# A change to a kernel

A Trainium2 kernel in raw Bass. Each change is traced through the code before it is run; then its result is given, and at the end why.

## The inputs

From the reference program:

~~~python
kernel_name = 'mk_adaln_d1_jaxref_r8_ed8d82'
~~~

The reference program's inputs, by name, type and shape:

~~~text
L0_attn_x: float32 [1, 1024, 256]
L0_attn_Wq: float32 [256, 256]
L0_attn_bq: float32 [256]
L0_attn_Wk: float32 [256, 256]
L0_attn_bk: float32 [256]
L0_attn_Wv: float32 [256, 256]
L0_attn_bv: float32 [256]
L0_attn_Wo: float32 [256, 256]
L0_attn_bo: float32 [256]
L0_attn_slopes: float32 [16]
L0_ffn_router_w: float32 [16, 256]
L0_ffn_expert_bias: float32 [16]
L0_ffn_gate_proj: float32 [16, 256, 224]
L0_ffn_up_proj: float32 [16, 256, 224]
L0_ffn_down_proj: float32 [16, 224, 256]
L0_c: float32 [1, 256]
L0_wmod: float32 [256, 1536]
~~~

## The kernel

This version passes the check below. Parts that the changes do not touch are left out, as marked.

~~~python
from contextlib import ExitStack
import numpy as np
import concourse.bass as bass
from concourse import mybir
F32 = mybir.dt.float32
BF16 = mybir.dt.bfloat16
U32 = mybir.dt.uint32
I32 = mybir.dt.int32
ALU = mybir.AluOpType
ACT = mybir.ActivationFunctionType
AX_X = mybir.AxisListType.X
P = 128
T = 1024
NT = T // P
E = 256
KE = E // P
H = 16
D = E // H
VW = D + 1
CH = 512
NCH = T // CH
TC = CH // P
LN_EPS = 1e-5
GATE_MIN = 0.25
# ... lines 25 to 27 left out
R_QK = 6 * D
R_AL = 6 * TC
R_M = 3
R_ALL = R_QK + R_AL + R_M
W_DIST = T + (NT - 1) * P
DIST0 = (NT - 1) * P
SLOTS = 4
NX = 16
# ... lines 36 to 40 left out
def host_constants():
# ... lines 42 to 44 left out
    dist = -np.abs(i - (np.arange(W_DIST)[None, :] - DIST0)).astype(np.float32)
# ... lines 46 to 49 left out
    alibi_sign = np.sign(np.arange(NT)[None, :] - c).astype(np.float32)
# ... lines 51 to 72 left out
def on_partitions(ap, n):
    return bass.AP(ap.tensor, ap.offset, [[0, n]] + [list(a) for a in ap.ap])
def adaln_block(nc, a, out):
    with ExitStack() as ctx:
        def sb(name, shape, dt=F32):
            return ctx.enter_context(nc.sbuf_tensor(name, shape, dt))
        def sem(name):
            return ctx.enter_context(nc.semaphore(name))
# ... lines 81 to 84 left out
        al_rows = dram("al_rows", [H, NCH, R_AL, T], BF16)
# ... lines 86 to 104 left out
        early = carver(flat_gu)
        qk_part = early([P, 2, KE, 3, T], BF16)
        wmod = early([P, KE, 6 * E])
        al_part = early([P, 6, T], BF16)
        xh = early([P, NT, E])
        early = carver(flat_dn)
# ... lines 111 to 119 stand in the diff
        wo_sb = sb("wo_sb", [P, KE, E])
        cond = sb("cond", [P, KE])
        cond_silu = sb("cond_silu", [P, KE])
        cond_bc = sb("cond_bc", [P, KE, P])
        modc = sb("modc", [P, 6, KE])
        gates = sb("gates", [P, 2, E])
        qk_bias = sb("qk_bias", [P, 2, KE])
        q_bias_s = sb("q_bias_s", [P, KE])
        v_bias = sb("v_bias", [P, E])
        o_bias = sb("o_bias", [P, E])
        x_bias = sb("x_bias", [P, NX])
        rwT = sb("rwT", [P, KE, NX])
        slopes = sb("slopes", [P, H])
        slope_hc = sb("slope_hc", [P, 1])
        ident = sb("ident", [P, P])
        merge = sb("merge", [P, NCH * VW])
# ... lines 136 to 146 stand in the diff
        v_st = sb("v_st", [P, 2, NT, 32])
        bias_t = sb("bias_t", [P, 2, W_DIST])
        bias_d = sb("bias_d", [P, SLOTS, P])
        slope_now = sb("slope_now", [P, 2, 1])
# ... lines 151 to 156 left out
        ident_b = sb("ident_b", [P, P], BF16)
        probs = sb("probs", [P, 4, T])
# ... lines 159 to 164 stand in the diff
        logits = late([P, NT, NX])
        top8 = late([P, NT, 8])
# ... lines 167 to 174 left out
        before = late([P, NT, NX])
# ... lines 176 to 206 left out
        ps = ctx.enter_context(nc.psum_tensor("ps", [P, 8, CH], F32))
        ps_max = [ps[:, 0, :], ps[:, 1, :]]
        ps_st = [ps[:, 2:4, :], ps[:, 4:6, :]]
        ps_o = ps[:, 6, :]
        ps_misc = ps[:, 7, :]
# ... lines 212 to 223 stand in the diff
        var_done = sem("var_done")
        std_done = sem("std_done")
        xh_done = sem("xh_done")
        pe_group = sem("pe_group")
        dve_evac = sem("dve_evac")
        act_evac = sem("act_evac")
# ... lines 230 to 244 stand in the diff
        negm_done = sem("negm_done")
        mT_ready = sem("mT_ready")
# ... lines 247 to 259 left out
        late_in = sem("late_in")
        wo_done = sem("wo_done")
        xg_done = sem("xg_done")
# ... lines 263 to 296 left out
        z_in = [sem(f"z_in{s}") for s in range(6)]
        z_used = sem("z_used")
# ... lines 299 to 307 stand in the diff
            s = dve_evac if emptied_by[group] == "dve" else act_evac
            eng.wait_ge(s, count(group, emptied_by[group]))
        def settle(eng):
            eng.sem_inc(settled, 1)
        def at(i, c, per=SLOTS, k=1):
            return k * (4 * i + c)
        def is0(i):
            return isinstance(i, int) and i == 0
# ... lines 316 to 337 left out
        def _(sp):
            for k in range(2):
# ... lines 340 to 383 stand in the diff
                    sp.dma_start(m_rows[at(i, g)].rearrange("r i x -> (r i) x"), m_row[:]).then_inc(m_stored, 16)
# ... lines 385 to 391 stand in the diff
            for hf in range(NCH):
                sp.wait_ge(xn_done, TC * hf + TC)
                sp.dma_start(xn_rows.rearrange("(t p) e -> p t e", p=P)[:, TC * hf:TC * hf + TC, :],
                             xn[:, TC * hf:TC * hf + TC, :]).then_inc(xn_stored, 16)
            for s in range(4):
                sp.wait_ge(scattered[s], 16 * len(range(s, MAX_TILES, 4)))
            for t in range(NT):
                s = t % 6
                if t >= 6:
                    sp.wait_ge(acc_done, t - 6 + 1)
                sp.dma_start(z_sb[s], z_rows.rearrange("(j t p) e -> p t j e", p=P, j=TOPK)[:, t]).then_inc(z_in[s], 16)
            for t in range(NT):
                sp.wait_ge(acc_done, t + 1)
                sp.dma_start(out[P * t:P * t + P, :], x_sb[:, t, :]).then_inc(out_stored, 16)
            sp.wait_ge(out_stored, 16 * NT)
# ... lines 407 to 444 stand in the diff
                    if probabilities:
                        first = is0(i) and c == 0
                        act.wait_ge(st_ready, at(i, c, k=NT) + j + 1)
                        if not first or j >= 4:
                            act.wait_ge(pv_done, at(i, c, k=4) + (j - 4) // 2 + 1)
                        act.activation(probs[:, j % 4, :], ps_st[j % 2].rearrange("p b n -> p (b n)"),
# ... lines 451 to 456 stand in the diff
                act.wait_ge(pv_done, at(i, c, k=4) + 4)
                if not (is0(i) and c == 0):
                    act.wait_ge(ot_ready, at(i, c) + 1)
                act.copy(o_sb[:], ps_o).then_inc(o_evac, 1)
            def evac_rows(i, g):
# ... lines 462 to 464 left out
                act.copy(m_row[:], ps_misc[0:R_M * NT, 256:256 + P]).then_inc(m_evac, 1)
# ... lines 466 to 476 left out
            for g in range(4):
                hf, k = g // KE, g % KE
                act.wait_ge(xnT_ready, g + 1)
                act.activation(hT[:, k, CH * hf:CH * hf + CH], ps[:, 4 + g, :], ACT.Identity,
                               bias=modc[:, 3, k:k + 1], scale=modc[:, 4, k:k + 1]).then_inc(xnT_evac, 1)
            act.wait_ge(top_shift, 1)
            act.activation(top_e, top_w, ACT.Exp).then_inc(top_exp, 1)
            def tile(i, c):
# ... lines 485 to 490 left out
                if k is None or 0 <= k - 1 < MAX_TILES:
# ... lines 492 to 494 left out
                    act.copy(hidT[0:IH, (c - 1) % 2], ps[0:IH, 4 + (c - 1) % 2, 0:2 * P].rearrange("p (a n) -> p a n", a=2)).then_inc(hidT_evac, 1)
                if k is None or k + 1 < MAX_TILES:
# ... lines 497 to 499 left out
                    act.activation(xT[:, (c + 1) % 2, 0, :], ps[:, 0, 0:P], ACT.Identity,
                                   bias=modc[:, 3, 0:1], scale=modc[:, 4, 0:1]).then_inc(xT_act, 1)
            tiles(act, tile, -1, MAX_TILES + 1)
        @block.gpsimd
        def _(pool):
# ... lines 505 to 532 stand in the diff
                    pool.dma_start(w_gu[:, bass.ds(n, 1), :, INTER * half:INTER * half + INTER],
                                   a[name][bass.ds(n, 1)].rearrange("x (k p) n -> p x k n", p=P)).then_inc(w_done, 16)
                pool.dma_start(w_dn[0:IH, bass.ds(n, 1), :, :],
                               a["down_proj"][bass.ds(n, 1)].rearrange("x (k p) n -> p x k n", p=IH)).then_inc(w_done, 16)
            def step(i, c):
                static = isinstance(i, int)
                h = 4 * i + c if static else None
                if static and h == 0:
# ... lines 541 to 557 stand in the diff
            def tile(i, c):
                k = 4 * i + c if isinstance(i, int) else None
                if k is None or 0 <= k + 3 < MAX_TILES:
# ... lines 561 to 565 left out
                    pool.tensor_copy(idx[:, s, :].unsqueeze(1), tab_i[:, bass.ds(at(i, c + 3), 1), :]).then_inc(idx_cp, 1)
# ... lines 567 to 571 left out
                if k is None or 0 <= k - 3 < MAX_TILES:
# ... lines 573 to 575 left out
                    pool.tensor_copy(idx_s[:, s, :].unsqueeze(1), tab_i[:, bass.ds(at(i, c - 3), 1), 1:2]).then_inc(idx_s_cp, 1)
                    pool.wait_ge(idx_s_cp, at(i, c - 3) + 1)
                    settle(pool)
                    pool.indirect_dma_start(z_rows, bass.IndirectOffsetOnAxis(ap=idx_s[:, s, :].bitcast(U32), axis=0),
                                            y_sb[:, s, :], None, bounds_check=TOPK * T - 1,
                                            oob_is_err=False).then_inc(scattered[s], 16)
            tiles(pool, tile, -3, MAX_TILES + 3)
        @block.vector
# ... lines 584 to 589 stand in the diff
                dve.wait_ge(dve_chain, chain[0])
            for t in range(NT):
                if t % 4 == 0:
                    dve.wait_ge(x_in[t // 4], 16)
                last = dve.bn_stats(stats[:, t, :], x_sb[:, t, :])
            link(last)
            for t in range(NT):
# ... lines 597 to 672 stand in the diff
                            settle(dve)
                            off = DIST0 + CH * half - P * q
                            dve.tensor_tensor_reduce(
                                junk[:, half, :], ps_max[half], bias_t[:, g % 2, off:off + CH], 1.0, -3.0e38,
                                ALU.add, ALU.max, mx[:, g % 2, q, half:half + 1]).then_inc(max_used, 1)
# ... lines 678 to 690 left out
            def split_rows(i, g, n):
                full, rest, part = negm[:, g % 2, :], m_rest[:], m_part[:, g % 2]
# ... lines 693 to 816 left out
            for t in range(NT):
                s = t % 6
                dve.wait_ge(z_in[s], 16 * (t // 6 + 1))
                for j in range(TOPK):
                    ins = dve.scalar_tensor_tensor(out=x_sb[:, t, :], in0=z_sb[s][:, j, :], scalar=top_w[:, t, j:j + 1],
                                                   in1=x_sb[:, t, :], op0=ALU.mult, op1=ALU.add)
                    if j < TOPK - 1:
                        link(ins)
                ins.then_inc(acc_done, 1)
# ... lines 826 to 897 stand in the diff
                        scores(i, c + 2, j, 1)
                    if probabilities:
# ... lines 900 to 904 left out
                    if rows and j == 3:
                        rows_t(i, c + 1)
# ... lines 907 to 913 stand in the diff
                    loaded(i, c)
                n = 2 * q + half
                if n >= 2 or not (is0(i) and c == 0):
                    pe.wait_ge(max_used, at(i, c, k=16) + n - 1)
                pe.matmul(ps_max[half], q_st[0:R_QK, s, q * P:q * P + P],
                          k_st[0:R_QK, 0, s, CH * half:CH * half + CH], start=True, stop=True).then_inc(max_ready, 1)
            def scores_t(i, c, j):
# ... lines 921 to 927 stand in the diff
                    pe.matmul(ps_st[j % 2][:, ch, :], k_st[0:R_ALL, ch, s, j * P:j * P + P],
                              q_st[0:R_ALL, s, CH * ch:CH * ch + CH], start=True, stop=j // TC != ch)
# ... lines 930 to 946 left out
            def rows_t(i, g):
# ... lines 948 to 953 stand in the diff
                pe.wait_ge(o_evac, at(i, c) + 1)
                if not (is0(i) and c == 0):
# ... lines 956 to 963 left out
            pe.wait_ge(consts_in, 16 * 5)
            pe.sem_inc(ot_ready, 1)
# ... lines 966 to 972 stand in the diff
                    if t >= 2:
# ... lines 974 to 1075 left out
~~~

## The check

Each version is built for the chip and then run in the instruction-level simulator with its race detector on. The run must end, and the outputs must be finite and agree with the reference within bounds. A version can fail by a data race, a semaphore race, a deadlock, NaN or inf, wrong values, a read of memory that it has not written, or a refusal by the build. The simulator fills memory that was never written with NaN and refuses most reads of bytes that still belong to an earlier tile.

## Change 1, to the kernel above

~~~diff
--- before.py
+++ after.py
@@ -111,9 +111,10 @@
         w_raw = early([P, 4, KE, E])
         wT = early([P, 4, KE, E])
         al_key = early([P, T])
-        qk_f = early([P, CH])
-        qk_r = early([P, CH])
-        gsign = early([P, 2, E])
+        gsign = al_key[:, 0:2 * E].rearrange("p (g e) -> p g e", g=2)
+        gabs = al_key[:, 2 * E:].rearrange("p (g e) -> p g e", g=2)
+        qk_f = early([P, 2, CH])
+        qk_r = early([P, 2, CH])
         rw_raw = early([NX, E])
         x_sb = sb("x_sb", [P, NT, E])
         hT = sb("hT", [P, KE, T])
@@ -136,11 +137,13 @@
         triangle = sb("triangle", [P, 2, P], BF16)
         route = sb("route", [P, NX + NT + NTAB + P + NT * TOPK])
         dist = sb("dist", [P, W_DIST])
+        table_call = sb("table_call", [1, 1])
         stats = sb("stats", [P, NT, 6])
         mv = sb("mv", [P, NT, 2])
         std = sb("std", [P, NT])
         rstd = sb("rstd", [P, NT])
         al_sign = sb("al_sign", [P, NT])
+        sign_part = sb("sign_part", [P, 3, NT], BF16)
         v_all = sb("v_all", [P, NT, E])
         q_st = sb("q_st", [P, SLOTS, T], BF16)
         k_st = sb("k_st", [P, NCH, SLOTS, T], BF16)
@@ -159,6 +162,7 @@
         o_sb = sb("o_sb", [P, CH])
         rsum = sb("rsum", [P, TC, NCH])
         attn = sb("attn", [P, NCH, TC, E])
+        al_rest = attn[:].rearrange("p c t e -> p (c t e)")[:, 0:T]
         xn = v_all
         late = carver(bias_t[:].rearrange("p s n -> p (s n)"))
         attT = late([P, 2, KE, P])
@@ -212,12 +216,13 @@
         ps_ot = ps_misc[:, 0:TC * NCH * VW].rearrange("p (t c d) -> p t c d", t=TC, c=NCH)
         x_in = [sem("x_in0"), sem("x_in1")]
         cond_in = sem("cond_in")
-        wmod_in = sem("wmod_in")
-        w_in = sem("w_in")
+        wmod_in = [sem("wmod_in0"), sem("wmod_in1")]
+        w_in = [sem(f"w_in{w}") for w in range(4)]
         ident_in = sem("ident_in")
         consts_in = sem("consts_in")
         dist_in = sem("dist_in")
         al_in = sem("al_in")
+        sign_in = sem("sign_in")
         rows_in = sem("rows_in")
         silu_done = sem("silu_done")
         bc_done = sem("bc_done")
@@ -230,15 +235,24 @@
         mod_done = sem("mod_done")
         dve_chain = sem("dve_chain")
         q_bias_done = sem("q_bias_done")
+        preload = sem("preload")
+        sign_done = sem("sign_done")
+        pool_chain = sem("pool_chain")
+        raw_mod = sem("raw_mod")
+        qk_first = sem("qk_first")
+        qk_rest = sem("qk_rest")
+        qk_second = sem("qk_second")
         qk_split = sem("qk_split")
         qk_stored = [sem("qk_stored0"), sem("qk_stored1")]
         al_done = sem("al_done")
         al_stored = sem("al_stored")
         v_done = sem("v_done")
         st_in = [sem(f"st_in{s}") for s in range(SLOTS)]
+        al_ld = [sem(f"al_ld{s}") for s in range(SLOTS)]
         v_init = sem("v_init")
         slope_cp = sem("slope_cp")
-        bias_done = sem("bias_done")
+        bias_t_done = sem("bias_t_done")
+        bias_d_done = sem("bias_d_done")
         v_staged = sem("v_staged")
         max_ready = sem("max_ready")
         max_used = sem("max_used")
@@ -299,9 +313,10 @@
         acc_done = sem("acc_done")
         out_stored = sem("out_stored")
         block = ctx.enter_context(nc.Block())
-        WT0, MODC, GATE, XT0, Q0, K0, V0, Q1, K1 = 0, 4, 5, 6, 10, 12, 14, 18, 20
-        N_GROUPS = 22
-        emptied_by = ["dve"] * 6 + ["act"] * 4 + ["act"] * 4 + ["dve"] * 4 + ["act"] * 4
+        WQ, WK, MODA, XT, Q0, K0, WV, WO, MODB, GATE, V0, Q1, K1 = 0, 1, 2, 3, 7, 9, 11, 12, 13, 14, 15, 19, 21
+        N_GROUPS = 23
+        emptied_by = (["dve"] * 3 + ["act", "dve"] * 2 + ["act"] * 16)
+        bank_of = [0, 1, 2, 3, 4, 5, 6, 7, 2, 3, 4, 5, 6, 2, 3, 4, 5, 6, 2, 3, 4, 5, 6]
         def count(group, engine):
             return sum(e == engine for e in emptied_by[:group + 1])
         def wait_emptied(eng, group):
@@ -340,44 +355,56 @@
                 sp.dma_start(x_sb[:, 4 * k:4 * k + 4, :],
                              a["x"].rearrange("(t p) e -> p t e", p=P)[:, 4 * k:4 * k + 4, :]).then_inc(x_in[k], 16)
             sp.dma_start(ident[:], a["ident"]).then_inc(ident_in, 16)
-            for n, w in enumerate(("Wq", "Wk", "Wv", "Wo")):
-                sp.dma_start(w_raw[:, n], a[w].rearrange("(k p) e -> p k e", p=P)).then_inc(w_in, 16)
+            def load_w(n):
+                w = a[("Wq", "Wk", "Wv", "Wo")[n]]
+                sp.dma_start(w_raw[:, n], w.rearrange("(k p) e -> p k e", p=P)).then_inc(w_in[n], 16)
+            load_w(0)
+            load_w(1)
+            sp.dma_start(al_sign[:], a["alibi_sign"]).then_inc(sign_in, 16)
+            sp.dma_start(slope_hc[:], bass.AP(a["slopes"].tensor, a["slopes"].offset, [[1, H], [0, NT], [1, 1]])).then_inc(sign_in, 16)
             sp.dma_start(al_key[:], a["alibi_key"]).then_inc(al_in, 16)
-            sp.dma_start(al_sign[:], a["alibi_sign"]).then_inc(al_in, 16)
-            sp.dma_start(slope_hc[:], bass.AP(a["slopes"].tensor, a["slopes"].offset, [[1, H], [0, NT], [1, 1]])).then_inc(al_in, 16)
+            sp.dma_start(slopes[:], on_partitions(a["slopes"], P)).then_inc(dist_in, 16)
+            sp.dma_start(dist[:], a["dist"]).then_inc(dist_in, 16)
+            load_w(2)
+            load_w(3)
             sp.dma_start(rw_raw, a["router_w"]).then_inc(late_in, 16)
-            sp.dma_start(dist[:], a["dist"]).then_inc(dist_in, 16)
-            sp.dma_start(slopes[:], on_partitions(a["slopes"], P)).then_inc(dist_in, 16)
             for s in range(SLOTS):
                 sp.dma_start(q_st[R_QK:R_QK + R_AL, s, :], a["query_rows"].bitcast(BF16)).then_inc(rows_in, 16)
                 for ch in range(NCH):
                     sp.dma_start(k_st[R_QK + R_AL:R_ALL, ch, s, :], a["one_rows"].bitcast(BF16)).then_inc(rows_in, 16)
-            sp.wait_ge(al_done, 1)
-            for g in range(6):
-                sp.dma_start(al_rows[:, :, TC * g:TC * g + TC, :], al_part[:, g, :]).then_inc(al_stored, 16)
             def store_qk(f):
                 for w, (rows, parts) in enumerate(((q_rows, Q_PARTS), (k_rows, K_PARTS))):
                     sp.wait_ge(qk_split, 4 * f + 2 * w + 2)
                     for g, part in enumerate(parts):
                         sp.dma_start(rows[HT * f:HT * f + HT, D * g:D * g + D, :],
                                      qk_part[:, w, f, part, :]).then_inc(qk_stored[f], 16)
-            def load_head(i, c):
+            def load_qk(i, c):
                 s, h = c % SLOTS, at(i, c)
                 sp.dma_start(q_st[0:R_QK, s, :], q_rows[h]).then_inc(st_in[s], 16)
                 for ch in range(NCH):
                     sp.dma_start(k_st[0:R_QK, ch, s, :], k_rows[h]).then_inc(st_in[s], 16)
-                    sp.dma_start(k_st[R_QK:R_QK + R_AL, ch, s, :], al_rows[h, ch]).then_inc(st_in[s], 16)
+            def load_al(i, c):
+                s, h = c % SLOTS, at(i, c)
+                for ch in range(NCH):
+                    sp.dma_start(k_st[R_QK:R_QK + R_AL, ch, s, :], al_rows[h, ch]).then_inc(al_ld[s], 16)
             store_qk(0)
             sp.wait_ge(qk_stored[0], 16 * 12)
+            load_qk(0, 0)
+            load_qk(0, 1)
+            sp.wait_ge(al_done, 1)
+            sp.wait_ge(sign_done, 1)
+            for g in range(6):
+                sp.dma_start(al_rows[:, :, TC * g:TC * g + TC, :], al_part[:, g, :]).then_inc(al_stored, 16)
             sp.wait_ge(al_stored, 16 * 6)
-            load_head(0, 0)
-            load_head(0, 1)
+            load_al(0, 0)
+            load_al(0, 1)
             def step(i, c):
                 _, rows, _, _ = kind(i, c)
                 if not isinstance(i, int) or 2 <= 4 * i + c + 3 < H:
                     if not isinstance(i, int) or 4 * i + c >= 1:
                         sp.wait_ge(st_ready, at(i, c, k=NT))
-                    load_head(i, c + 3)
+                    load_qk(i, c + 3)
+                    load_al(i, c + 3)
                 if rows:
                     g = c + 1
                     sp.wait_ge(m_evac, at(i, g) + 1)
@@ -385,7 +412,7 @@
                     sp.wait_ge(m_stored, at(i, g, k=16) + 16)
                     sp.dma_start(q_st[R_QK + R_AL:R_ALL, g % SLOTS, :],
                                  m_rows[at(i, g)].rearrange("r i x -> r (i x)")).then_inc(m_in, 16)
-                if is0(i) and c == -1:
+                if is0(i) and c == 0:
                     store_qk(1)
                     sp.wait_ge(qk_stored[1], 16 * 12)
             steps(sp, step)
@@ -407,38 +434,75 @@
         @block.scalar
         def _(act):
             act.dma_start(cond[:], a["c"].rearrange("o (k p) -> p (o k)", p=P), allow_slow_non_contiguous=True).then_inc(cond_in, 16)
-            act.dma_start(wmod[:], a["wmod"].rearrange("(k p) m -> p k m", p=P)).then_inc(wmod_in, 16)
+            wm = a["wmod"].rearrange("(k p) m -> p k m", p=P)
+            act.dma_start(wmod[:, :, 0:2 * E], wm[:, :, 0:2 * E]).then_inc(wmod_in[0], 16)
             for n, b in enumerate(("bq", "bk")):
                 act.dma_start(qk_bias[:, n, :], a[b].rearrange("(k p) -> p k", p=P), allow_slow_non_contiguous=True).then_inc(consts_in, 16)
             act.dma_start(v_bias[:], on_partitions(a["bv"], P)).then_inc(consts_in, 16)
             act.dma_start(o_bias[:], on_partitions(a["bo"], P)).then_inc(consts_in, 16)
             act.dma_start(merge[:], a["merge"]).then_inc(consts_in, 16)
+            act.dma_start(wmod[:, :, 2 * E:], wm[:, :, 2 * E:]).then_inc(wmod_in[1], 16)
             act.dma_start(x_bias[:], on_partitions(a["expert_bias"], P)).then_inc(late_in, 16)
             act.dma_start(triangle[:].rearrange("p a b -> p (a b)"), a["triangle"].bitcast(BF16)).then_inc(late_in, 16)
             act.dma_start(route[:], a["route"]).then_inc(late_in, 16)
+            act.wait_ge(preload, 1)
+            act.activation(table_call[:], table_call[:], ACT.Sqrt)
+            act.wait_ge(var_done, 1)
+            act.activation(std[:], std[:], ACT.Sqrt).then_inc(std_done, 1)
             act.wait_ge(cond_in, 16)
             act.activation(cond_silu[:], cond[:], ACT.Silu).then_inc(silu_done, 1)
-            act.wait_ge(var_done, 1)
-            act.activation(std[:], std[:], ACT.Sqrt).then_inc(std_done, 1)
             act.wait_ge(mod_done, 1)
-            for g in range(4):
-                ch, k = g // KE, g % KE
-                act.wait_ge(pe_group, XT0 + g + 1)
-                act.activation(hT[:, k, CH * ch:CH * ch + CH], ps[:, (XT0 + g) % 8, :], ACT.Identity,
-                               bias=modc[:, 0, k:k + 1], scale=modc[:, 1, k:k + 1]).then_inc(act_evac, 1)
+            for ch in range(NCH):
+                g = XT + KE * ch
+                act.wait_ge(pe_group, g + 1)
+                act.activation(hT[:, 0, CH * ch:CH * ch + CH], ps[:, bank_of[g], :], ACT.Identity,
+                               bias=modc[:, 0, 0:1], scale=modc[:, 1, 0:1]).then_inc(act_evac, 1)
+            def evac_qk(n, g, w, f, ch):
+                act.wait_ge(pe_group, g + 1)
+                if n >= 2:
+                    act.wait_ge(qk_rest, n - 1)
+                bias = q_bias_s[:, f:f + 1] if w == 0 else qk_bias[:, 1, f:f + 1]
+                act.activation(qk_f[:, n % 2], ps[:, bank_of[g], :], ACT.Identity, bias=bias,
+                               scale=D ** -0.5 if w == 0 else 1.0).then_inc(act_evac, 1)
+                act.wait_ge(act_evac, count(g, "act"))
+                act.copy(qk_part[:, w, f, 0, CH * ch:CH * ch + CH], qk_f[:, n % 2]).then_inc(qk_first, 1)
+            def second_part(n, w, f, ch):
+                act.wait_ge(qk_rest, n + 1)
+                act.copy(qk_part[:, w, f, 1, CH * ch:CH * ch + CH], qk_r[:, n % 2]).then_inc(qk_second, 1)
+            def make_bias_t(i, c, third):
+                if not (isinstance(i, int) and 4 * i + c < 2):
+                    act.wait_ge(max_used, at(i, c - 1, k=16))
+                settle(act)
+                w = W_DIST // 3
+                act.activation(bias_t[:, c % 2, w * third:w * third + w], dist[:, w * third:w * third + w], ACT.Identity,
+                               scale=slopes[:, bass.ds(at(i, c), 1)]).then_inc(bias_t_done, 1)
             act.wait_ge(consts_in, 16 * 5)
             act.wait_ge(q_bias_done, 1)
-            n = 0
-            for g0, w, f in ((Q0, 0, 0), (K0, 1, 0), (Q1, 0, 1), (K1, 1, 1)):
-                for ch in range(NCH):
-                    g = g0 + ch
-                    act.wait_ge(pe_group, g + 1)
-                    if n:
-                        act.wait_ge(qk_split, n)
-                    bias = q_bias_s[:, f:f + 1] if w == 0 else qk_bias[:, 1, f:f + 1]
-                    act.activation(qk_f[:], ps[:, g % 8, :], ACT.Identity, bias=bias,
-                                   scale=D ** -0.5 if w == 0 else 1.0).then_inc(act_evac, 1)
-                    n += 1
+            for n in range(4):
+                evac_qk(n, Q0 + n, n // 2, 0, n % 2)
+            act.wait_ge(dist_in, 32)
+            for h in range(2):
+                for third in range(3):
+                    make_bias_t(0, h, third)
+            act.activation(table_call[:], table_call[:], ACT.Exp)
+            for w in range(2, 4):
+                act.wait_ge(pe_group, WV + w - 1)
+                act.copy(wT[:, w].rearrange("p k f -> p (k f)"), ps[:, bank_of[WV + w - 2], :]).then_inc(act_evac, 1)
+            act.wait_ge(pe_group, MODB + 1)
+            act.copy(modc[:, 2:6, :].rearrange("p m k -> p (m k)"), ps[:, bank_of[MODB], 0:4 * KE]).then_inc(raw_mod, 1)
+            act.copy(rwT[:].rearrange("p k n -> p (k n)"), ps[:, bank_of[MODB], 32:32 + KE * NX]).then_inc(act_evac, 1)
+            act.wait_ge(pe_group, GATE + 1)
+            act.copy(gates[:].rearrange("p g e -> p (g e)"), ps[:, bank_of[GATE], :]).then_inc(act_evac, 1)
+            for g in range(4):
+                act.wait_ge(pe_group, V0 + g + 1)
+                act.copy(v_all[:, 2 * g:2 * g + 2, :].rearrange("p t e -> p (t e)"), ps[:, bank_of[V0 + g], :]).then_inc(act_evac, 1)
+            for n in range(4, 8):
+                evac_qk(n, Q1 + n - 4, (n - 4) // 2, 1, n % 2)
+                if n > 4:
+                    second_part(n - 1, (n - 5) // 2, 1, (n - 1) % 2)
+            second_part(7, 1, 1, 1)
+            for third in range(3):
+                make_bias_t(0, 2, third)
             def step(i, c):
                 _, rows, probabilities, output = kind(i, c)
                 for j in range(NT):
@@ -451,6 +515,8 @@
                                        ACT.Exp).then_inc(exp_done, 1)
                     if output and j == 1:
                         evac_o(i, c - 1)
+                    if j in (3, 5, 7) and (not isinstance(i, int) or 0 <= 4 * i + c and 4 * i + c + 3 < H):
+                        make_bias_t(i, c + 3, (j - 3) // 2)
                     if rows and j == 4:
                         evac_rows(i, c + 1)
             def evac_o(i, c):
@@ -505,28 +571,75 @@
             pool.memset(v_st[:], 0.0).then_inc(v_init, 1)
             pool.wait_ge(v_init, 1)
             pool.memset(v_st[:, :, :, D:D + 1], 1.0).then_inc(v_init, 1)
-            def make_bias(i, c):
+            def make_bias_d(i, c):
                 s = c % 2
-                first = isinstance(i, int) and 4 * i + c < 2
-                if not first:
-                    pool.wait_ge(bias_done, at(i, c, k=2) - 2)
+                if not (isinstance(i, int) and 4 * i + c < 2):
+                    pool.wait_ge(bias_d_done, at(i, c) - 1)
                 pool.tensor_copy(slope_now[:, s, :], slopes[:, bass.ds(at(i, c), 1)]).then_inc(slope_cp, 1)
                 pool.wait_ge(slope_cp, at(i, c) + 1)
-                if not first:
-                    pool.wait_ge(max_used, at(i, c - 1, k=16))
-                settle(pool)
-                pool.tensor_scalar(bias_t[:, s, :], dist[:], slope_now[:, s, :], None, ALU.mult).then_inc(bias_done, 1)
                 if not isinstance(i, int) or 4 * i + c >= SLOTS:
                     pool.wait_ge(st_ready, at(i, c - 3, k=NT))
                 settle(pool)
                 pool.tensor_scalar(bias_d[:, c % SLOTS, :], dist[:, DIST0:DIST0 + P], slope_now[:, s, :], None,
-                                   ALU.mult).then_inc(bias_done, 1)
+                                   ALU.mult).then_inc(bias_d_done, 1)
             def stage_v(i, c):
                 if not isinstance(i, int) or 4 * i + c >= 2:
                     pool.wait_ge(pv_done, at(i, c - 1, k=4))
                 pool.tensor_copy(v_st[:, c % 2, :, 0:D], v_all[:, :, bass.ds(at(i, c, k=D), D)]).then_inc(v_staged, 1)
+            chain = [0]
+            def link(ins):
+                chain[0] += 1
+                ins.then_inc(pool_chain, 1)
+                pool.wait_ge(pool_chain, chain[0])
+            pool.wait_ge(al_in, 16)
+            pool.wait_ge(sign_in, 32)
+            link(pool.tensor_scalar(al_key[:], al_key[:], slope_hc[:, 0:1], None, ALU.mult))
+            link(pool.tensor_copy(al_part[:, 0, :], al_key[:]))
+            link(pool.tensor_tensor(al_rest[:], al_key[:], al_part[:, 0, :], ALU.subtract))
+            def third_part(n, w, f, ch):
+                pool.wait_ge(qk_second, n + 1)
+                pool.tensor_tensor(qk_part[:, w, f, 2, CH * ch:CH * ch + CH], qk_r[:, n % 2],
+                                   qk_part[:, w, f, 1, CH * ch:CH * ch + CH], ALU.subtract).then_inc(qk_split, 1)
+            def rest_of(n, w, f, ch):
+                pool.wait_ge(qk_first, n + 1)
+                pool.wait_ge(qk_split, n - 1)
+                pool.tensor_tensor(qk_r[:, n % 2], qk_f[:, n % 2], qk_part[:, w, f, 0, CH * ch:CH * ch + CH],
+                                   ALU.subtract).then_inc(qk_rest, 1)
+            for n in range(4):
+                third_part(n, n // 2, 0, n % 2)
+            link(pool.tensor_copy(al_part[:, 1, :], al_rest[:]))
+            pool.tensor_tensor(al_part[:, 2, :], al_rest[:], al_part[:, 1, :], ALU.subtract).then_inc(al_done, 1)
+            pool.wait_ge(consts_in, 16 * 5)
+            for g in range(4):
+                pool.wait_ge(act_evac, count(V0 + g, "act"))
+                last = pool.tensor_tensor(v_all[:, 2 * g:2 * g + 2, :], v_all[:, 2 * g:2 * g + 2, :],
+                                          v_bias[:].unsqueeze(1).broadcast_to([P, 2, E]), ALU.add)
+                last.then_inc(v_done, 1)
+            pool.wait_ge(v_init, 2)
+            pool.wait_ge(v_done, 4)
+            stage_v(0, 0)
+            stage_v(0, 1)
             pool.wait_ge(dist_in, 32)
-            make_bias(0, 0)
+            for h in range(3):
+                make_bias_d(0, h)
+            for n in range(4, 8):
+                rest_of(n, (n - 4) // 2, 1, n % 2)
+                if n > 4:
+                    third_part(n - 1, (n - 5) // 2, 1, (n - 1) % 2)
+            third_part(7, 1, 1, 1)
+            pool.wait_ge(raw_mod, 1)
+            pool.tensor_scalar(modc[:, 4, :], modc[:, 4, :], 1.0, None, ALU.add).then_inc(raw_mod, 1)
+            pool.wait_ge(act_evac, count(GATE, "act"))
+            link(pool.tensor_scalar(gsign[:], gates[:], 0.0, 2.0, ALU.is_ge, ALU.mult))
+            link(pool.tensor_scalar(gsign[:], gsign[:], -1.0, None, ALU.add))
+            link(pool.tensor_tensor(gabs[:], gates[:], gsign[:], ALU.mult))
+            link(pool.tensor_scalar(gabs[:], gabs[:], GATE_MIN, None, ALU.max))
+            link(pool.tensor_tensor(gates[:], gabs[:], gsign[:], ALU.mult))
+            pool.wait_ge(act_evac, count(WO, "act"))
+            pool.tensor_tensor(wo_sb[:], wT[:, 3], gates[:, 0:1, :].broadcast_to([P, KE, E]), ALU.mult).then_inc(wo_done, 1)
+            link(pool.tensor_tensor(o_bias[:], o_bias[:], gates[:, 0, :], ALU.mult))
+            pool.wait_ge(xh_done, NT)
+            pool.tensor_tensor(x_sb[:], x_sb[:], o_bias[:].unsqueeze(1).broadcast_to([P, NT, E]), ALU.add).then_inc(xg_done, 1)
             def load_expert(i, c):
                 n = at(i, c)
                 for half, name in enumerate(("gate_proj", "up_proj")):
@@ -541,17 +654,14 @@
                     for f in range(KE):
                         pool.wait_ge(qk_stored[f], 16 * 12)
                     pool.wait_ge(al_stored, 16 * 6)
-                    pool.wait_ge(wo_done, 2)
+                    pool.wait_ge(wo_done, 1)
                     pool.wait_ge(pe_group, N_GROUPS)
+                if not static or 1 <= h and h + 1 < H:
+                    stage_v(i, c + 1)
+                if not static or 0 <= h and h + 3 < H:
+                    make_bias_d(i, c + 3)
                 if not static or h >= 0:
                     load_expert(i, c)
-                if not static or h + 3 < H:
-                    make_bias(i, c + 3)
-                if is0(i) and c == -1:
-                    pool.wait_ge(v_init, 2)
-                    pool.wait_ge(v_done, 4)
-                if not static or 0 <= h + 1 < H:
-                    stage_v(i, c + 1)
             steps(pool, step)
             pool.wait_ge(tab_done, 1)
             pool.wait_ge(xn_stored, 32)
@@ -584,6 +694,7 @@
         def _(dve):
             chain = [0]
             dve.sem_inc(ot_used, 1)
+            dve.memset(table_call[:], 1.0).then_inc(preload, 1)
             def link(ins):
                 chain[0] += 1
                 ins.then_inc(dve_chain, 1)
@@ -597,76 +708,52 @@
                 last = dve.bn_aggr(mv[:, t, :], stats[:, t, :])
             link(last)
             dve.tensor_scalar(std[:], mv[:, :, 1], LN_EPS, None, ALU.add).then_inc(var_done, 1)
-            dve.wait_ge(silu_done, 1)
-            dve.tensor_copy(cond_bc[:], cond_silu[:].unsqueeze(2).broadcast_to([P, KE, P])).then_inc(bc_done, 1)
+            dve.wait_ge(sign_in, 32)
+            link(dve.tensor_scalar(al_sign[:], al_sign[:], slope_hc[:, 0:1], None, ALU.mult))
+            link(dve.tensor_copy(sign_part[:, 0, :], al_sign[:]))
+            link(dve.tensor_tensor(al_sign[:], al_sign[:], sign_part[:, 0, :], ALU.subtract))
+            link(dve.tensor_copy(sign_part[:, 1, :], al_sign[:]))
+            link(dve.tensor_tensor(sign_part[:, 2, :], al_sign[:], sign_part[:, 1, :], ALU.subtract))
+            dve.tensor_copy(al_part[:, 3:6, :].rearrange("p g (j n) -> p g j n", n=P),
+                            sign_part[:].unsqueeze(3).broadcast_to([P, 3, NT, P])).then_inc(sign_done, 1)
             dve.wait_ge(std_done, 1)
             link(dve.reciprocal(rstd[:], std[:]))
             for t in range(NT):
                 dve.tensor_scalar(xh[:, t, :], x_sb[:, t, :], mv[:, t, 0:1], rstd[:, t:t + 1],
                                   ALU.subtract, ALU.mult).then_inc(xh_done, 1)
-            for w in range(4):
-                dve.wait_ge(pe_group, WT0 + w + 1)
-                dve.tensor_copy(wT[:, w].rearrange("p k f -> p (k f)"), ps[:, WT0 + w, :]).then_inc(dve_evac, 1)
-            dve.wait_ge(ident_in, 16)
-            dve.wait_ge(pe_group, MODC + 1)
-            dve.tensor_copy(modc[:].rearrange("p m k -> p (m k)"), ps[:, MODC, 0:6 * KE]).then_inc(dve_evac, 1)
-            dve.wait_ge(dve_evac, MODC + 1)
-            dve.tensor_copy(rwT[:].rearrange("p k n -> p (k n)"), ps[:, MODC, 32:32 + KE * NX]).then_inc(wo_done, 1)
-            for m in (1, 4):
-                last = dve.tensor_scalar(modc[:, m, :], modc[:, m, :], 1.0, None, ALU.add)
-            last.then_inc(mod_done, 1)
-            dve.wait_ge(pe_group, GATE + 1)
-            link(dve.tensor_copy(gates[:].rearrange("p g e -> p (g e)"), ps[:, GATE, :]))
-            link(dve.tensor_scalar(gsign[:], gates[:], 0.0, 2.0, ALU.is_ge, ALU.mult))
-            dve.wait_ge(dve_chain, chain[0])
-            dve.tensor_scalar(gsign[:], gsign[:], -1.0, None, ALU.add).then_inc(dve_evac, 1)
-            dve.wait_ge(dve_evac, GATE + 1)
-            link(dve.scalar_tensor_tensor(out=gates[:], in0=gates[:], scalar=-1.0, in1=gates[:],
-                                          op0=ALU.mult, op1=ALU.max))
-            link(dve.scalar_tensor_tensor(out=gates[:], in0=gates[:], scalar=GATE_MIN, in1=gsign[:],
-                                          op0=ALU.max, op1=ALU.mult))
+            for w in range(2):
+                dve.wait_ge(pe_group, WQ + w + 1)
+                dve.tensor_copy(wT[:, w].rearrange("p k f -> p (k f)"), ps[:, bank_of[WQ + w], :]).then_inc(dve_evac, 1)
+            dve.wait_ge(pe_group, MODA + 1)
+            dve.tensor_copy(modc[:, 0:2, :].rearrange("p m k -> p (m k)"), ps[:, bank_of[MODA], 0:2 * KE]).then_inc(dve_evac, 1)
+            dve.wait_ge(dve_evac, MODA + 1)
+            dve.tensor_scalar(modc[:, 1, :], modc[:, 1, :], 1.0, None, ALU.add).then_inc(mod_done, 1)
+            dve.wait_ge(mod_done, 1)
+            for ch in range(NCH):
+                g = XT + KE * ch + 1
+                dve.wait_ge(pe_group, g + 1)
+                dve.tensor_scalar(hT[:, 1, CH * ch:CH * ch + CH], ps[:, bank_of[g], :], modc[:, 1, 1:2], modc[:, 0, 1:2],
+                                  ALU.mult, ALU.add).then_inc(dve_evac, 1)
+            dve.tensor_copy(cond_bc[:], cond_silu[:].unsqueeze(2).broadcast_to([P, KE, P])).then_inc(bc_done, 1)
             dve.tensor_copy(ident_b[:], ident[:])
             dve.wait_ge(consts_in, 16 * 5)
-            dve.tensor_tensor(wo_sb[:], wT[:, 3], gates[:, 0:1, :].broadcast_to([P, KE, E]), ALU.mult).then_inc(wo_done, 1)
-            link(dve.tensor_tensor(o_bias[:], o_bias[:], gates[:, 0, :], ALU.mult))
             dve.tensor_scalar(q_bias_s[:], qk_bias[:, 0, :], D ** -0.5, None, ALU.mult).then_inc(q_bias_done, 1)
-            def split(parts, full, rest):
-                link(dve.tensor_copy(parts[0], full))
-                link(dve.tensor_tensor(rest, full, parts[0], ALU.subtract))
-                link(dve.tensor_copy(parts[1], rest))
-                return dve.tensor_tensor(parts[2], rest, parts[1], ALU.subtract)
-            dve.wait_ge(al_in, 16 * 3)
-            link(dve.tensor_scalar(al_key[:], al_key[:], slope_hc[:, 0:1], None, ALU.mult))
-            spare = attn[:].rearrange("p c t e -> p (c t e)")[:, 0:T]
-            link(split([al_part[:, g, :] for g in range(3)], al_key[:], spare))
-            link(dve.tensor_scalar(al_sign[:], al_sign[:], slope_hc[:, 0:1], None, ALU.mult))
-            link(dve.tensor_copy(al_key[:].rearrange("p (j n) -> p j n", n=P),
-                                 al_sign[:].unsqueeze(2).broadcast_to([P, NT, P])))
-            split([al_part[:, 3 + g, :] for g in range(3)], al_key[:], spare).then_inc(al_done, 1)
-            def split_qk(n, w, f, ch):
-                dve.wait_ge(act_evac, 4 + n + 1)
-                part = [qk_part[:, w, f, g, CH * ch:CH * ch + CH] for g in range(3)]
-                split(part, qk_f[:], qk_r[:]).then_inc(qk_split, 1)
-                dve.wait_ge(qk_split, n + 1)
             for n in range(4):
-                split_qk(n, n // 2, 0, n % 2)
-            for g in range(4):
-                dve.wait_ge(pe_group, V0 + g + 1)
-                dve.tensor_tensor(v_all[:, 2 * g:2 * g + 2, :],
-                                  ps[:, (V0 + g) % 8, :].rearrange("p (t e) -> p t e", t=2),
-                                  v_bias[:].unsqueeze(1).broadcast_to([P, 2, E]), ALU.add).then_inc(dve_evac, 1)
-            dve.wait_ge(dve_evac, count(N_GROUPS - 1, "dve"))
-            dve.tensor_copy(rsum[0:1, 0, 0:1], v_all[0:1, 0, 0:1]).then_inc(v_done, 4)
-            for n in range(4, 8):
-                split_qk(n, (n - 4) // 2, 1, n % 2)
-            dve.tensor_tensor(x_sb[:], x_sb[:], o_bias[:].unsqueeze(1).broadcast_to([P, NT, E]), ALU.add).then_inc(xg_done, 1)
+                w, ch = n // 2, n % 2
+                dve.wait_ge(qk_first, n + 1)
+                if n >= 2:
+                    dve.wait_ge(qk_split, n - 1)
+                dve.tensor_tensor(qk_r[:, n % 2], qk_f[:, n % 2], qk_part[:, w, 0, 0, CH * ch:CH * ch + CH],
+                                  ALU.subtract).then_inc(qk_rest, 1)
+                dve.wait_ge(qk_rest, n + 1)
+                dve.tensor_copy(qk_part[:, w, 0, 1, CH * ch:CH * ch + CH], qk_r[:, n % 2]).then_inc(qk_second, 1)
             def step(i, c):
                 maxima, rows, _, output = kind(i, c)
                 g = c + 2
                 for q in range(NT):
                     if maxima:
                         if q == 0:
-                            dve.wait_ge(bias_done, at(i, g, k=2) + 1)
+                            dve.wait_ge(bias_t_done, at(i, g, k=3) + 3)
                         for half in range(NCH):
                             n = 2 * q + half
                             dve.wait_ge(max_ready, at(i, g, k=16) + n + 1)
@@ -826,72 +913,92 @@
         @block.tensor
         def _(pe):
             def group(g):
-                if g >= 8:
-                    wait_emptied(pe, g - 8)
-                return ps[:, g % 8, :]
-            pe.wait_ge(ident_in, 16)
-            for w in range(4):
-                pe.wait_ge(w_in, 16 * 4)
-                b = group(WT0 + w)
+                b = bank_of[g]
+                if b in bank_of[:g]:
+                    wait_emptied(pe, max(n for n in range(g) if bank_of[n] == b))
+                return ps[:, b, :]
+            def transpose_w(w, g):
+                pe.wait_ge(w_in[w], 16)
+                b = group(g)
                 for k in range(KE):
                     for f in range(KE):
                         last = pe.transpose(b[:, k * E + f * P:k * E + f * P + P],
                                             w_raw[:, w, f, k * P:k * P + P], ident[:])
                 last.then_inc(pe_group, 1)
-            pe.wait_ge(wmod_in, 16)
+            def modulations(b, first, n):
+                for m in range(KE * n):
+                    for k in range(KE):
+                        o = (KE * first + m) * P
+                        last = pe.matmul(b[:, m:m + 1], wmod[:, k, o:o + P], cond_silu[:, k:k + 1],
+                                         start=(k == 0), stop=(k == KE - 1))
+                return last
+            def project_t(g0, w, f, ch):
+                b = group(g0 + ch)
+                for k in range(KE):
+                    last = pe.matmul(b, wT[:, w, k, f * P:f * P + P], hT[:, k, CH * ch:CH * ch + CH],
+                                     start=(k == 0), stop=(k == KE - 1))
+                last.then_inc(pe_group, 1)
+            def between(n):
+                if n < 2:
+                    transpose_w(2 + n, WV + n)
+                elif n == 2:
+                    pe.wait_ge(wmod_in[1], 16)
+                    b = group(MODB)
+                    modulations(b, 2, 4)
+                    pe.wait_ge(late_in, 16 * 4)
+                    for k in range(KE):
+                        last = pe.transpose(b[:, 32 + k * NX:32 + k * NX + NX], rw_raw[:, k * P:k * P + P], ident[0:NX, 0:NX])
+                    last.then_inc(pe_group, 1)
+                elif n == 3:
+                    pe.wait_ge(bc_done, 1)
+                    b = group(GATE)
+                    for n, m in enumerate((2, 5)):
+                        for k in range(KE):
+                            last = pe.matmul(b[:, n * E:n * E + E], cond_bc[:, k, :], wmod[:, k, m * E:m * E + E],
+                                             start=(k == 0), stop=(k == KE - 1))
+                    last.then_inc(pe_group, 1)
+                elif n < 8:
+                    pe.wait_ge(act_evac, count(WV, "act"))
+                    b = group(V0 + n - 4)
+                    for half in range(2):
+                        t = 2 * (n - 4) + half
+                        for k in range(KE):
+                            last = pe.matmul(b[:, half * E:half * E + E], hT[:, k, t * P:t * P + P], wT[:, 2, k, :],
+                                             start=(k == 0), stop=(k == KE - 1))
+                    last.then_inc(pe_group, 1)
+                elif n < 10:
+                    project_t(Q1, 0, 1, n - 8)
+                elif n < 12:
+                    project_t(K1, 1, 1, n - 10)
+            pe.wait_ge(ident_in, 16)
+            for w in range(2):
+                transpose_w(w, WQ + w)
+            pe.wait_ge(wmod_in[0], 16)
             pe.wait_ge(silu_done, 1)
-            b = group(MODC)
-            for m in range(6 * KE):
-                for k in range(KE):
-                    last = pe.matmul(b[:, m:m + 1], wmod[:, k, m * P:m * P + P], cond_silu[:, k:k + 1],
-                                     start=(k == 0), stop=(k == KE - 1))
-            pe.wait_ge(late_in, 16 * 4)
-            for k in range(KE):
-                last = pe.transpose(b[:, 32 + k * NX:32 + k * NX + NX], rw_raw[:, k * P:k * P + P], ident[0:NX, 0:NX])
-            last.then_inc(pe_group, 1)
-            pe.wait_ge(bc_done, 1)
-            b = group(GATE)
-            for n, m in enumerate((2, 5)):
-                for k in range(KE):
-                    last = pe.matmul(b[:, n * E:n * E + E], cond_bc[:, k, :], wmod[:, k, m * E:m * E + E],
-                                     start=(k == 0), stop=(k == KE - 1))
-            last.then_inc(pe_group, 1)
-            for g in range(4):
-                ch, k = g // KE, g % KE
+            modulations(group(MODA), 0, 2).then_inc(pe_group, 1)
+            for n in range(4):
+                ch, k = n // KE, n % KE
                 pe.wait_ge(xh_done, TC * ch + TC)
-                b = group(XT0 + g)
+                b = group(XT + n)
                 for t in range(TC):
                     last = pe.transpose(b[:, t * P:t * P + P], xh[:, TC * ch + t, k * P:k * P + P], ident[:])
                 last.then_inc(pe_group, 1)
-            pe.wait_ge(dve_evac, 4)
-            def project_t(g0, w, f):
+            for g0, w in ((Q0, 0), (K0, 1)):
                 for ch in range(NCH):
-                    pe.wait_ge(act_evac, 2 * ch + 2)
-                    b = group(g0 + ch)
-                    for k in range(KE):
-                        last = pe.matmul(b, wT[:, w, k, f * P:f * P + P], hT[:, k, CH * ch:CH * ch + CH],
-                                         start=(k == 0), stop=(k == KE - 1))
-                    last.then_inc(pe_group, 1)
-            project_t(Q0, 0, 0)
-            project_t(K0, 1, 0)
-            for g in range(4):
-                b = group(V0 + g)
-                for n in range(2):
-                    t = 2 * g + n
-                    for k in range(KE):
-                        last = pe.matmul(b[:, n * E:n * E + E], hT[:, k, t * P:t * P + P], wT[:, 2, k, :],
-                                         start=(k == 0), stop=(k == KE - 1))
-                last.then_inc(pe_group, 1)
-            project_t(Q1, 0, 1)
-            project_t(K1, 1, 1)
-            pe.wait_ge(act_evac, count(N_GROUPS - 1, "act"))
-            pe.wait_ge(dve_evac, count(N_GROUPS - 1, "dve"))
-            pe.wait_ge(rows_in, 16 * 3 * SLOTS)
+                    pe.wait_ge(act_evac, count(XT + KE * ch, "act"))
+                    pe.wait_ge(dve_evac, count(XT + KE * ch + 1, "dve"))
+                    project_t(g0, w, 0, ch)
+            pe.wait_ge(dve_evac, WK + 1)
             def step(i, c):
                 maxima, rows, probabilities, output = kind(i, c)
+                if is0(i) and c == 0:
+                    pe.wait_ge(act_evac, count(N_GROUPS - 1, "act"))
+                    pe.wait_ge(rows_in, 16 * 3 * SLOTS)
                 for j in range(NT):
                     if maxima:
                         scores(i, c + 2, j, 0)
+                    if is0(i) and c < 0:
+                        between(NT * (c + 2) + j)
                     if probabilities:
                         scores_t(i, c, j)
                     if maxima:
@@ -907,7 +1014,7 @@
                     if output and j == 5:
                         merge_o(i, c - 1)
             def loaded(i, c):
-                pe.wait_ge(st_in[c % SLOTS], 80 * (i + c // SLOTS) + 80)
+                pe.wait_ge(st_in[c % SLOTS], 48 * (i + c // SLOTS) + 48)
             def scores(i, c, q, half):
                 s = c % SLOTS
                 if q == 0 and half == 0:
@@ -921,7 +1028,8 @@
                 s = c % SLOTS
                 if j == 0:
                     pe.wait_ge(m_in, at(i, c, k=16) + 16)
-                    pe.wait_ge(bias_done, at(i, c, k=2) + 2)
+                    pe.wait_ge(al_ld[s], 32 * (i + c // SLOTS) + 32)
+                    pe.wait_ge(bias_d_done, at(i, c) + 1)
                 if j >= 2 or not (is0(i) and c == 0):
                     pe.wait_ge(exp_done, at(i, c, k=NT) + j - 1)
                 for ch in range(NCH):
@@ -948,6 +1056,8 @@
                 pe.wait_ge(m_chain, at(i, g, k=4) + 4)
                 if not (is0(i) and g < 2):
                     pe.wait_ge(ot_used, at(i, g) - 1)
+                if is0(i) and g == 0:
+                    pe.wait_ge(act_evac, count(Q0, "act"))
                 pe.matmul(ps_misc[0:R_M * NT, 256:256 + P], m_part[:, g % 2].rearrange("p r i -> p (r i)"), ident_b[:],
                           start=True, stop=True).then_inc(mT_ready, 1)
             def merge_o(i, c):
@@ -966,7 +1076,7 @@
             steps(pe, step)
             sum_pv(3, 3, 3)
             merge_o(3, 3)
-            pe.wait_ge(wo_done, 2)
+            pe.wait_ge(wo_done, 1)
             for t in range(NT + 1):
                 if t < NT:
                     pe.wait_ge(ot_used, H + 1)
~~~

### Trace

1. Hunks in order.
- Carver: `gsign`, `gabs` become views of `al_key`; `qk_f`, `qk_r` get two slots.
- `table_call`, `sign_part` added; `al_rest` views `attn`.
- Semaphores: `wmod_in`, `w_in` split; `sign_in`, `preload`, `sign_done`, `pool_chain`, `raw_mod`, `qk_first/rest/second`, `al_ld` added; `bias_done` split.
- PSUM groups renumbered to 23, with `bank_of` and a new `emptied_by`.
- SP: loads reordered, `load_head` split, `store_qk(1)` moved to step c=0.
- ACT: takes most evacuations, first and some second parts, and `bias_t` in thirds.
- Pool: ALiBi key split, third parts, v bias, gates, `wo_sb`, `x_sb` bias.
- DVE: sign split, half of `hT`, f=0 remainders.
- PE: later groups run through `between` inside steps c=-2 and c=-1; new waits in `scores_t` and `rows_t`.

2. Space and views. `flat_dn` holds 8192 (`w_raw`) + 8192 (`wT`) + 4096 (`al_key`) + 4096 + 4096 + 1024 = 29696 bytes in the printed allocations. `w_dn` for 16 experts, two k blocks of 256 floats, would be 32768 bytes; its declaration is left out. `al_key[:, 2 * E:]` is 512 columns, so (2, 256) fits. Other growth is 52 bytes.

3. Group tables. `emptied_by` has 3+4+16 = 23 entries and `bank_of` 23. PE order is WQ, WK, MODA, XT 3–6, Q0 7–8, K0 9–10, WV, WO, MODB, GATE, V 15–18, Q1 19–20, K1 21–22, so `pe_group` counts match. ACT evacuates 3, 5, 7, 8, 9, 10, then 11 to 22; DVE evacuates 0, 1, 2, 4, 6. Both programs have that order.

4. Bank reuse. Group 8 waits for MODA in bank 2 (`dve_evac` 3). Group 13 waits for group 8 (`act_evac` 4). Group 18 waits for MODB (`act_evac` 9): does that cover the first MODB copy, which increments only `raw_mod`? The `rwT` copy follows it on ACT, and the Trainium skill's PSUM page states that the ScalarE queue is strict FIFO, so its increment comes behind the first read. Group 22 waits for group 17 (13). Banks 0 and 1 become `ps_max` after `pe.wait_ge(dve_evac, WK + 1)`; banks 2–6 after `count(N_GROUPS - 1, "act")` = 18 at c=0. Bank 7 is first rewritten by `rows_t(0,0)`, behind `count(Q0, "act")` = 3.

5. Was the removed `dve.wait_ge(silu_done, 1)` needed by `cond_bc`? PE waits for `silu_done` before MODA, and DVE waits for `MODA + 1` before writing `cond_bc`. The order holds through PE. `hT[:, 1]` uses `modc` columns after `mod_done`; Q0 waits for `act_evac` 1 and `dve_evac` 4, then 2 and 5, which also covers `wT` 0 and 1.

6. Q/K split, n=0..7.
- n=2 on ACT overwrites `qk_f[0]` after `qk_rest` ≥ 1: DVE has read n=0. DVE overwrites `qk_r[0]` after `qk_split` ≥ 1: Pool's third part of n=0 is finished.
- n=4: ACT waits for `qk_rest` 3; Pool `rest_of(4)` waits for `qk_first` 5 and `qk_split` 3.
- n=6: ACT needs `qk_rest` 5, Pool's own n=4, which needs `qk_first` 5 and `qk_split` 3. `rest_of(6)` needs `qk_split` 5; `third_part(4)` is issued before it and needs `qk_second` 5, which ACT gives in its n=5 trip before evacuating n=6. No circle.
- n=7 closes through `second_part(7)` and `third_part(7)`.
Can two engines' increments of `qk_rest` mix? Pool reaches `rest_of(4)` only after `third_part(3)` waited for `qk_second` 4, which DVE gives after `qk_rest` 4. ACT's first `qk_second` needs `qk_rest` 5. Both handovers are ordered.

7. Head loads. `load_qk` makes 3 DMAs = 48, and `loaded` waits 48·(…)+48. `load_al` makes 2 = 32, matched in `scores_t`. `scores` reads only rows 0:R_QK. At step c the slot of head c−1 is reloaded after `st_ready` 8c, by when PE has waited on that slot's earlier `st_in` and `al_ld`; counts cannot mix. Heads 8–15 need `qk_stored[1]`, which SP waits for in step 0, where it loads only head 3.

8. Circle over step 0? Pool at h=0 waits for `qk_stored[1]`; SP gives it after `m_evac` 2, which needs ACT step 0 j=4 and PE `rows_t(0,1)`. PE needs `v_staged` for head 0, `bias_d` head 0 and `bias_t` head 2. Pool staged v 0 and 1 and `bias_d` 0–2 before its steps; ACT made `bias_t` 2 before its own. Pool's `rest_of` 4–7 also precedes its steps, so `act_evac` 18 is reachable. No cycle.

9. Circle over c=-2? PE's `scores(0,0)` needs `st_in[0]` 48, hence f=0 splits, none of which needs `between`. DVE needs `bias_t_done` 3, made by ACT before WV. ACT's head 2 bias waits for `max_used` 16, all of head 0, finished without ACT steps. Pool's v add needs `act_evac` 11, produced in step c=-2.

10. Bias reuse. `bias_t` for head c+3 waits for `max_used` 16(c+2), covering head c+1 in the same slot; thirds are 1920/3 = 640 columns and DVE waits 3·head+3. `bias_d` for head c+3 waits for `st_ready` 8c, covering head c−1. `stage_v` for head c+1 waits for `pv_done` 4c.

11. `scale=slopes[:, bass.ds(at(i, c), 1)]` takes a register offset in the middle loop. Pool still copies the slope to `slope_now` first. Is such a pointer legal for ACT? The ScalarE page allows a `[128,1]` pointer scale and names no refusal of a register address; the Trainium skill does not say more. A residual risk, not a fault shown.

12. ALiBi. Pool writes parts 0–2 with links, DVE parts 3–5 behind `sign_done`; SP waits for both. `sign_part[:, 2]` is linked before the broadcast copy. `gsign` overwrites `al_key` on Pool after the linked subtract that read it. `attn` is rewritten only in the output phase, behind `al_ld`, which follows `al_done`.

13. Expert overlay. Before loading, Pool waits for both `qk_stored`, `al_stored`, `wo_done` 1 and `pe_group` 23. Third parts reading `qk_r` precede `qk_stored[1]`; gates on `al_key` space are linked; `wT[:, 3]` is covered by `wo_done`. The `modc[:, 4]` add precedes `wo_done` on Pool, whose increment PE awaits before late work, so later ACT readers follow it.

14. Gates: sign is 2·(g≥0)−1, |g| = g·sign, then max with 0.25, times sign: the old value. `x_sb` is changed after `xh_done` 8. Pool's operands are all SBUF. `table_call` is memset before `preload`; its Exp read follows the Sqrt through `std_done`, `xh` and PE.

15. Weighing: no traced wait fails to close. The riskiest new access is the rewriting of `qk_r` across three engines, closed by `pool.wait_ge(qk_split, n - 1)`. The register-held ACT scale is the remaining uncertainty. The forecast is a pass.

Verdict before the run: it passes the check (chance of passing: 77 in 100).

### Result

The version passed the check.

## Why change 1 passed

A near version was refused by the build:

~~~text
AssertionError: tensor_tensor on nc.gpsimd: max with in0 dt.float32, in1 dt.float32 and out dt.float32 has no Pool-engine datapath: with a floating-point out the Pool engine runs only pow, or add, subtract and mult on floating-point inputs (neuron-cc: NCC_IBIR766 "the Pool engine only supports pow/add/subtract/mult for float TensorTensor", or NCC_IXCG966 / NCC_IXCG083 when in0 is a 32- or 64-bit integer); use nc.vector.tensor_tensor
  line 1184, in kernel: adaln_block(nc, aps, out)
  line 569, in adaln_block: @block.gpsimd
  line 636, in _: link(pool.tensor_tensor(gabs[:], gabs[:], gates[:], ALU.max))
~~~

From that version to this one:

~~~diff
--- before.py
+++ after.py
@@ -632,7 +632,6 @@
             pool.wait_ge(act_evac, count(GATE, "act"))
             link(pool.tensor_scalar(gsign[:], gates[:], 0.0, 2.0, ALU.is_ge, ALU.mult))
-            pool.tensor_scalar(gsign[:], gsign[:], -1.0, None, ALU.add)
-            link(pool.tensor_scalar(gabs[:], gates[:], -1.0, None, ALU.mult))
-            link(pool.tensor_tensor(gabs[:], gabs[:], gates[:], ALU.max))
+            link(pool.tensor_scalar(gsign[:], gsign[:], -1.0, None, ALU.add))
+            link(pool.tensor_tensor(gabs[:], gates[:], gsign[:], ALU.mult))
             link(pool.tensor_scalar(gabs[:], gabs[:], GATE_MIN, None, ALU.max))
             link(pool.tensor_tensor(gates[:], gabs[:], gsign[:], ALU.mult))
~~~

The near version broke where the gate arithmetic moves from VectorE to Pool. The removed code took the magnitude with `op0=ALU.mult, op1=ALU.max` in a `dve.scalar_tensor_tensor`. Pool cannot take that maximum between two float tensors. The near version had `link(pool.tensor_tensor(gabs[:], gabs[:], gates[:], ALU.max))`, and the build stopped at that line: with a float output, Pool's tensor_tensor runs only pow, or add, subtract and mult on float inputs. That rule comes from the message.

This version replaces it with `link(pool.tensor_tensor(gabs[:], gates[:], gsign[:], ALU.mult))`. `gsign` is 2·(g ≥ 0) − 1, so the product is |g|. The clamp stays a `tensor_scalar` with `ALU.max`, a different instruction form, which the build accepted. The final multiply by `gsign` gives max(|g|, 0.25) with g's sign, as before.

Since the product now reads `gsign` directly, the preceding `-1.0` add gained a `link`, which makes Pool wait on `pool_chain` before the read. The near version left that add unlinked, with other linked operations before the final read of `gsign`. The new product without the link was not run.

On a chip. No chip run of this version is shown, and a pass in the simulator leaves that open.

The trace in hindsight. The forecast was right. Step 14 comes nearest to deciding: it recomputed the gate values correctly and said "Pool's operands are all SBUF", but it did not test which operations Pool accepts between two float tensors, the one risk the near run exposes. Recounted: 23 groups, `act_evac` 18 at the end, waits 4, 9 and 13 for groups 13, 18 and 22, 11 for the first v add, thirds of 640 columns, 29696 bytes. Step 2's `w_dn` size and step 12's claim on `attn` rested partly on left-out lines. The pass settles step 11's doubt about the register-offset scale for the build and simulator only.

To carry over. When float elementwise work moves from VectorE to Pool, check each operation against what Pool's tensor_tensor accepts, since max between two float tensors is refused. If a product with a sign replaces it, check that the sign's last write is waited for first.
